# A change to a kernel

A Trainium2 kernel in raw Bass. Each change is traced through the code before it is run; then its result is given, and at the end why.

## The inputs

The reference program's inputs, by name, type and shape:

~~~text
L0_attn_inp: float32 [8, 512, 128]
L0_attn_W_logA: float32 [16, 1, 8]
L0_attn_b_logA: float32 [16, 1]
L0_attn_W_XBC: float32 [16, 136, 8]
L0_attn_b_XBC: float32 [16, 136]
L0_attn_W_gate: float32 [16, 8, 8]
L0_attn_b_gate: float32 [16, 8]
L0_attn_W_out: float32 [128, 128]
L0_attn_b_out: float32 [128]
L0_ffn_wqkv: float32 [2, 128, 1536]
L0_ffn_q_scale: float32 [2, 64]
L0_ffn_k_scale: float32 [2, 64]
L0_ffn_wo: float32 [2, 512, 128]
L0_ffn_ln_g: float32 [2, 128]
L0_ffn_ln_b: float32 [2, 128]
L0_ffn_w1: float32 [2, 128, 682]
L0_ffn_b1: float32 [2, 682]
L0_ffn_w2: float32 [2, 341, 128]
L0_ffn_b2: float32 [2, 128]
~~~

## The kernel

This version passes the check below. Parts that the changes do not touch are left out, as marked.

~~~python
from contextlib import ExitStack
import concourse.bass as bass
from concourse import mybir
F32 = mybir.dt.float32
BF16 = mybir.dt.bfloat16
ALU = mybir.AluOpType
ACT = mybir.ActivationFunctionType
AX = mybir.AxisListType
NB, T, D = 8, 512, 128
P = 128
NT = T // P
MH, CH, NS = 16, D // 16, 64
PAIRS = MH // 2
HQ = 4
XW = 160
PARTS = 80
EPS = 1e-5
HEADS, DH, WIN, DEPTH = 8, 64, 64, 2
HID = D * 4 * 2 // 3
F_QKV, F_O, F_1 = 0, 1536, 2048
F_2 = F_1 + 2 * HID
F_N = F_2 + 3 * P
C_ID, C_CAUSAL, C_MASK, C_MASK0, C_MEAN, C_NAT, C_OWN, C_SCAN, C_TAB = 0, 128, 256, 384, 512, 640, 768, 1024, 1536
C_SEL = C_TAB + 4 * NT * 64
C_NSEL = C_SEL + MH * P
C_N = C_NSEL + MH * P
W_B, W_C, W_X, W_G, W_O, W_LA, W_BB, W_BC, W_BG, W_BLA = 0, 1024, 2048, 2176, 2304, 2432, 2448, 2456, 2464, 2465
W_N = 2466
def mixer_phase(nc, x, wm, rows, consts, X1, XT):
    with ExitStack() as ctx:
        def sb(name, shape, dt=F32):
            return ctx.enter_context(nc.sbuf_tensor(name, shape, dt))
        def sem(name):
            return ctx.enter_context(nc.semaphore(name))
# ... lines 35 to 45 left out
        mean = sb("m_mean", [P, NT])
# ... lines 47 to 50 left out
        rstd = sb("m_rstd", [P, NT])
# ... lines 52 to 62 left out
        BT = sb("m_BT", [P, PAIRS, T])
        CT = sb("m_CT", [P, PAIRS, T])
        decay = sb("m_decay", [P, MH, T])
        sel_f = decay[:, 0:8, :].rearrange("p h t -> p (h t)")
        AG = sb("m_AG", [P, 4, T])
# ... lines 68 to 77 left out
        psP = [ctx.enter_context(nc.psum_tensor(f"m_ring{i}", [P, 512], F32)) for i in range(2)]
        psD = [ctx.enter_context(nc.psum_tensor(f"m_diff{i}", [P, 512], F32)) for i in range(2)]
        psG = [ctx.enter_context(nc.psum_tensor(f"m_G{i}", [P, 512], F32)) for i in range(2)]
        psY = ctx.enter_context(nc.psum_tensor("m_Y", [P, 512], F32))
        psI = ctx.enter_context(nc.psum_tensor("m_I", [P, 512], F32))
        ident = cst[:, C_ID:C_ID + P]
# ... lines 84 to 89 left out
        def counted(name, n):
            per[name] = n
            return name, sem(name), n
# ... lines 93 to 126 left out
        xT2_done = counted("m_xT2_done", 1)
        def has(eng, c, s, k=None):
            _, semaphore, n = c
            assert k is None or k > -n
            eng.wait_ge(semaphore, (s + 1) * n + (n if k is None else k))
        read_by = {"xT": (xnT_done, 1), "la": (la_done, 1), "X": (xb_done, 1), "gate": (gate_done, 1),
                   "start": (start_done, 1), "fade": (fade_done, 1), "o": (x1_done, 1), "x1T": (xT2_done, 1)}
# ... lines 134 to 136 left out
        def ring_use(name):
            i = ring.index(name)
            return i % 2, i // 2
        def ring_wait_free(eng, name, s):
            b, u = ring_use(name)
            before, k = read_by[ring[b::2][u - 1]]
            has(eng, before, s, k if u else k - before[2])
            return psP[b]
        def ring_wait_full(eng, name, s):
            b, u = ring_use(name)
            eng.wait_ge(ring_full[b], (s + 1) * uses[b] + u + 1)
            return psP[b]
        def filled(mm, name):
            mm.then_inc(ring_full[ring_use(name)[0]], 1)
# ... lines 151 to 158 left out
        def credit(eng, who):
            for _, semaphore, n in producers[who]:
                eng.sem_inc(semaphore, n)
        block = ctx.enter_context(nc.Block())
        @block.sync
        def _(sp):
            sp.dma_start(cst[:, :], consts[:, 0:C_TAB]).then_inc(s_const, 16)
            sp.dma_start(w[:, :], wm).then_inc(s_const, 16)
            sp.dma_start(sel_f, consts[:, C_SEL:C_N]).then_inc(s_const, 16)
            sp.dma_start(bias_x[:, :], rows[0:1, :].broadcast_to([P, D])).then_inc(s_const, 16)
            sp.dma_start(bias_o[:, :], rows[1:2, :].broadcast_to([P, D])).then_inc(s_const, 16)
            for s in range(NB):
                if s:
                    sp.wait_ge(s_x, 16 * s)
                sp.dma_start(X1[:, s * NT:(s + 1) * NT, :],
                             x[s].rearrange("(t p) d -> p t d", p=P)).then_inc(s_x, 16)
# ... lines 175 to 210 left out
                def intra(h):
                    g, j = h // HQ, h % HQ
                    has(pe, ag_done, s, h + 1)
                    if h == 0:
                        has(pe, xs_done, s)
                        has(pe, mix_done, s, 0)
                    for c in range(NT):
                        mm = pe.matmul(psY[32 * g:32 * g + 32, c * P:(c + 1) * P],
                                       x_spread[:, c * HQ + g, 32 * j:32 * j + 32], AG[:, h % 4, c * P:(c + 1) * P],
                                       start=(j == 0 and c == 0), stop=(j == HQ - 1), skip_group_check=True)
                    mm.then_inc(y_full[1], 1)
# ... lines 222 to 281 left out
        def _(act):
            credit(act, "act")
            act.wait_ge(s_const, 80)
            act.activation(ident_b[:, :], cst[:, C_ID:C_ID + P], ACT.Copy).then_inc(s_setup, 1)
            act.activation(nat_b[:, :], cst[:, C_NAT:C_NAT + P], ACT.Copy).then_inc(s_setup, 1)
            act.activation(causal_b[:, :, :], cst[:, C_CAUSAL:C_CAUSAL + P].unsqueeze(1).broadcast_to([P, NT, P]),
                           ACT.Copy).then_inc(s_setup, 1)
            act.activation(sel_b[:, :, :].rearrange("p h i -> p (h i)"), sel_f[:, 0:MH * P], ACT.Copy).then_inc(s_setup, 1)
            act.activation(nsel_b[:, :, :].rearrange("p h i -> p (h i)"), sel_f[:, MH * P:], ACT.Copy).then_inc(s_setup, 1)
            act.wait_ge(s_setup, 8)
            with act.Fori(0, NB) as s:
                def squares(which):
                    has(act, centred_done, s, which)
                    has(act, ve_done, s, 2 * which - 3)
                    act.activation(csq[:, :, :], centred[:, :, :], ACT.Square).then_inc(csq_done[1], 1)
                squares(1)
                bank = ring_wait_full(act, "xT", s)
                act.activation(xnT[:, :], bank[:, :], ACT.Copy).then_inc(xnT_done[1], 1)
                bank = ring_wait_full(act, "la", s)
                has(act, cum_done, s, 0)
                act.activation(log_a[:, :], bank[0:MH, :], ACT.Identity,
                               bias=w[0:MH, W_BLA:W_BLA + 1]).then_inc(la_done[1], 1)
                has(act, cum_done, s)
                has(act, diff_full, s, 0)
                act.activation(cum_parts[0:MH, :], cum[:, :], ACT.Copy).then_inc(part_done[1], 1)
                has(act, xb_done, s)
                has(act, y_full, s, 0)
                has(act, xf_done, s, 0)
                act.activation(x_spread[:, :, :].rearrange("p a (h x) -> p a h x", x=40)[:, :, :, 0:CH],
                               x_biased[:, :].rearrange("p (a h x) -> p a h x", h=HQ, x=CH),
                               ACT.Silu).then_inc(xs_done[1], 1)
                has(act, rest_done, s, 1)
                act.activation(part2[:, :], rest1[:, :], ACT.Copy).then_inc(part_done[1], 1)
                act.activation(cum_parts[32:32 + MH, :], rest1[:, :], ACT.Copy).then_inc(part_done[1], 1)
                for p in range(PAIRS):
                    for k, off, to in (("B", W_BB, BT), ("C", W_BC, CT)):
                        bank = ring_wait_full(act, f"{k}{p}", s)
                        act.activation(to[:, p, :], bank[:, :], ACT.Silu,
                                       bias=w[:, off + p:off + p + 1]).then_inc(bc_done[1], 1)
                    if p == 0:
                        has(act, rest_done, s, 2)
                        act.activation(cum_parts[64:64 + MH, :], rest2[:, :], ACT.Copy).then_inc(part_done[1], 1)
                bank = ring_wait_full(act, "gate", s)
                act.activation(gate[:, :], bank[:, :], ACT.Identity, bias=w[:, W_BG:W_BG + 1]).then_inc(gate_done[1], 1)
                bank = ring_wait_full(act, "start", s)
                act.activation(from_start[:, :], bank[:, :], ACT.Exp).then_inc(start_done[1], 1)
                bank = ring_wait_full(act, "fade", s)
                act.activation(chunk_decay[:, :, :].rearrange("p c d -> p (c d)"), bank[:, 0:(NT - 2) * D],
                               ACT.Exp).then_inc(fade_done[1], 1)
                for h in range(MH):
                    has(act, diff_full, s, h + 1)
                    act.activation(decay[:, h, :], psD[h % 2][:, :], ACT.Exp).then_inc(decay_done[1], 1)
                for i in range(6):
                    bank = ring_wait_full(act, f"Bt{i}", s)
                    act.activation(B_tok[:, i // 2, (i % 2) * 512:(i % 2) * 512 + 512], bank[:, :],
                                   ACT.Copy).then_inc(bt_done[1], 1)
                squares(2)
                bank = ring_wait_full(act, "x1T", s)
                act.activation(XT[:, bass.ds(s * T, T)], bank[:, :], ACT.Copy).then_inc(xT2_done[1], 1)
        @block.gpsimd
        def _(pool):
            credit(pool, "pool")
            pool.memset(half_neg[:, :], -0.5).then_inc(s_setup, 1)
            pool.memset(cum_parts[:, :], 0.0).then_inc(s_setup, 1)
            pool.memset(x_spread[:, :, :], 0.0).then_inc(s_setup, 1)
            pool.wait_ge(s_setup, 8)
            with pool.Fori(0, NB) as s:
                has(pool, ve_done, s, 2)
                pool.tensor_tensor(rstd[:, :], var_eps[:, :], half_neg[:, :], ALU.pow).then_inc(rstd_done[1], 1)
                pool.wait_ge(s_x, (s + 1) * 16)
                has(pool, x1_done, s, 0)
                pool.tensor_tensor(x_plus[:, :].rearrange("p (t d) -> p t d", d=D), X1[:, bass.ds(s * NT, NT), :],
                                   bias_o[:, :].unsqueeze(1).broadcast_to([P, NT, D]), ALU.add).then_inc(plus_done[1], 1)
                has(pool, ve_done, s, 4)
                pool.tensor_tensor(rstd[:, :], var_eps[:, :], half_neg[:, :], ALU.pow).then_inc(rstd_done[1], 1)
        @block.vector
        def _(dve):
# ... lines 359 to 361 left out
            with dve.Fori(0, NB) as s:
                tiles = X1[:, bass.ds(s * NT, NT), :]
                def normalise(which, out, out_done):
                    def spread(v):
                        return v.unsqueeze(2).broadcast_to([P, NT, D])
                    dve.nop(nofuse=True)
                    dve.tensor_reduce(sums[:, :], tiles, AX.X, ALU.add).then_inc(mean_done[1], 1)
                    has(dve, mean_done, s, 2 * which - 1)
                    dve.tensor_scalar(mean[:, :], sums[:, :], 1 / D, None, ALU.mult).then_inc(mean_done[1], 1)
                    has(dve, mean_done, s, 2 * which)
                    dve.tensor_tensor(centred[:, :, :], tiles, spread(mean[:, :]), ALU.subtract).then_inc(centred_done[1], 1)
                    has(dve, csq_done, s, which)
                    dve.tensor_reduce(square_sums[:, :], csq[:, :, :], AX.X, ALU.add).then_inc(ve_done[1], 1)
                    has(dve, ve_done, s, 2 * which - 1)
                    dve.tensor_scalar(var_eps[:, :], square_sums[:, :], 1 / D, EPS, ALU.mult, ALU.add).then_inc(ve_done[1], 1)
                    has(dve, rstd_done, s, which)
                    dve.tensor_tensor(out[:, :, :], centred[:, :, :], spread(rstd[:, :]), ALU.mult).then_inc(out_done[1], 1)
                dve.wait_ge(s_x, (s + 1) * 16)
                has(dve, xn2_done, s, 0)
# ... lines 381 to 440 left out
def layers_phase(nc, wf, vecs, qk_scales, consts, XT):
    with ExitStack() as ctx:
        def sb(name, shape, dt=F32):
            return ctx.enter_context(nc.sbuf_tensor(name, shape, dt))
        def ps(name):
            return ctx.enter_context(nc.psum_tensor(name, [P, 512], F32))
        def sem(name):
            return ctx.enter_context(nc.semaphore(name))
# ... lines 449 to 459 left out
        sq = sb("f_sq", [P, 2, 512])
        qk = sb("f_qk", [P, 2, 512])
# ... lines 462 to 466 left out
        qk_n = sb("f_qk_n", [P, 2 * 512])
        qT = sb("f_qT", [P, 4, P])
        kT = sb("f_kT", [P, 4, WIN + T])
        V_here = sb("f_V_here", [P, NT, HEADS, DH + 1])
        V_prev = sb("f_V_prev", [P, NT, HEADS, DH + 1])
        masked = sb("f_masked", [P, 8, P])
        top = sb("f_top", [P, 8])
        probs = sb("f_probs", [P, 8, P])
        PT = sb("f_PT", [P, 8, P])
        rden = sb("f_rden", [P, 8])
        o_tok = sb("f_o_tok", [P, 512])
        oT = sb("f_oT", [P, 4, T])
# ... lines 479 to 482 left out
        rstd = sb("f_rstd", [P, NT])
# ... lines 484 to 486 left out
        ps0, ps1, ps2, psF, psE, psO, psU, psW = (ps(f"f_bank{i}") for i in range(8))
        psS, psV = (psE, psO), (psU, psW)
        ident, mean_m = cst[:, C_ID:C_ID + P], cst[:, C_MEAN:C_MEAN + P]
        masks = [cst[:, m:m + P] for m in (C_MASK0, C_MASK)]
        def counted(name, n):
            return sem("f_" + name), n
# ... lines 493 to 495 left out
        q_full, k_full, v_full = counted("q_full", 4), counted("k_full", 4), counted("v_full", 4)
        sq_done, qk_done, v_done = counted("sq_done", 8), counted("qk_done", 8), counted("v_done", 4)
        ssq_done, cos_done, sin_done = counted("ssq_done", 8), counted("cos_done", 4), counted("sin_done", 4)
        rnorm_done, rot_done, unit_done = counted("rnorm_done", 4), counted("rot_done", 4), counted("unit_done", 4)
        tq_full, tk_full = counted("tq_full", 4), counted("tk_full", 4)
        tq_done, tk_done = counted("tq_done", 4), counted("tk_done", 4)
        sim_full = counted("sim_full", 8)
        masked_done, top_done, less_done = counted("masked_done", 8), counted("top_done", 4), counted("less_done", 4)
        probs_done = counted("probs_done", 4)
        pt_full, pt_done = counted("pt_full", 8), counted("pt_done", 8)
        pv_full, rden_done, o_done = counted("pv_full", 8), counted("rden_done", 8), counted("o_done", 8)
        ot_full, ot_done = counted("ot_full", 4), counted("ot_done", 4)
# ... lines 508 to 510 left out
        gelu_done, hid_done, y_done = counted("gelu_done", 3), counted("hid_done", 3), counted("y_done", 1)
        f_order = {"wo": (x2_done, 1), "mean": (h2c_done, 1), "var": (ve_done, 1), "rstd": (h2n_done, 1),
                   "g0": (gelu_done, 1), "g1": (gelu_done, 2), "g2": (gelu_done, 3),
                   "a0": (hid_done, 1), "a1": (hid_done, 2), "a2": (hid_done, 3), "y": (y_done, 1)}
        names = list(f_order)
        producers = {
            "pe": [q_full, k_full, v_full, tq_full, tk_full, sim_full, pt_full, pv_full, ot_full, f_full],
            "act": [hT_done, sq_done, qk_done, v_done, tq_done, tk_done, probs_done, pt_done, ot_done, h2_done,
                    h2sq_done, gelu_done],
            "dve": [ssq_done, cos_done, sin_done, masked_done, top_done, less_done, rden_done, o_done, x2_done,
                    h2c_done, ve_done, h2n_done, hid_done, y_done],
            "pool": [rnorm_done, rot_done, unit_done, rstd_done],
        }
        def credit(eng, who):
            for semaphore, n in producers[who]:
                eng.sem_inc(semaphore, n)
        def has(eng, c, G, k=None):
            l, s = G
            assert k is None or k > -c[1]
            eng.wait_ge(c[0], (l * NB + s + 1) * c[1] + (c[1] if k is None else k))
        def f_bank(eng, name, G):
            i = names.index(name)
            before, k = f_order[names[i - 1]]
            has(eng, before, G, k if i else k - before[1])
            return psF
        def f_wait(eng, name, G):
            has(eng, f_full, G, names.index(name) + 1)
            return psF
        def tile_back(l, s, t, back):
            ds, at = divmod(t - back, NT)
            if isinstance(s, int) and not 0 <= s + ds < NB:
                return None
            return (l, s + ds), at
        def seq_back(l, s, back):
            if isinstance(s, int) and not 0 <= s - back < NB:
                return None
            return l, s - back
        slots = {(2, 2): ("wo", 1), (2, 3): ("mean", 1), (3, 1): ("var", 1), (3, 2): ("rstd", 1), (3, 3): ("g0", 1),
                 (0, 1): ("g1", 2), (0, 2): ("g2", 2), (0, 3): ("a0", 2), (1, 1): ("a1", 2), (1, 2): ("a2", 2),
                 (1, 3): ("y", 2)}
        def f_slot(l, s, t, n, do):
            if (t, n) in slots:
                name, back = slots[t, n]
                G = seq_back(l, s, back)
                if G is not None:
                    do(name, G)
        def over_layers(eng, body, start=lambda l: None):
            with eng.Fori(0, DEPTH) as l:
                start(l)
                for s in (0, 1):
                    body(l, s)
                with eng.Fori(2, NB) as s:
                    body(l, s)
                for s in (NB, NB + 1):
                    body(l, s)
        def rows_of(c):
            return min(P, HID - c * P)
        block = ctx.enter_context(nc.Block())
        @block.sync
        def _(sp):
            sp.dma_start(cst[:, :], consts[:, 0:C_OWN]).then_inc(s_const, 16)
            sp.dma_start(tab[:, :, :, :].rearrange("p a t d -> p (a t d)"), consts[:, C_TAB:C_SEL]).then_inc(s_const, 16)
            with sp.Fori(0, DEPTH) as l:
                sp.wait_ge(y_done[0], l * NB + 1)
                sp.dma_start(w[:, :], wf[bass.ds(l, 1), :, :].rearrange("a p n -> (a p) n")).then_inc(s_w, 16)
                sp.dma_start(vec[:, :], vecs[bass.ds(l, 1), :, :].rearrange("a p n -> (a p) n")).then_inc(s_w, 16)
                sp.dma_start(scales[:, :, :].rearrange("p a d -> p (a d)"),
                             qk_scales[bass.ds(l, 1), :].broadcast_to([P, 2 * DH])).then_inc(s_w, 16)
        @block.tensor
        def _(pe):
# ... lines 581 to 583 left out
            def start(l):
                pe.wait_ge(s_w, (l + 1) * 48)
                for c in range(6):
                    r, at = rows_of(c % 3), (c // 3) * HID + (c % 3) * P
                    mm = pe.matmul(psF[0:r, c:c + 1], w[:, F_1 + at:F_1 + at + r], vec[:, 7:8], start=True, stop=True)
                mm.then_inc(b1_full[0], 1)
                pe.wait_ge(w1s_done[0], l + 1)
                pe.wait_ge(tab_done[0], (l + 1) * 8)
            def half(name, G):
                bank = f_bank(pe, name, G)
                if name == "wo":
                    has(pe, ot_done, G)
                    for p in range(4):
                        mm = pe.matmul(bank[:, :], w[:, F_O + p * P:F_O + (p + 1) * P], oT[:, p, :], start=(p == 0),
                                       stop=(p == 3))
                elif name == "mean":
                    has(pe, h2_done, G)
                    mm = pe.matmul(bank[:, :], mean_m, h2T[:, :], start=True, stop=True)
                elif name == "var":
                    has(pe, h2sq_done, G)
                    for t in range(NT):
                        mm = pe.matmul(bank[:, t:t + 1], h2sq[:, t * P:(t + 1) * P], mean_m[:, 0:1], start=True, stop=True)
                elif name == "rstd":
                    has(pe, rstd_done, G)
                    for t in range(NT):
                        mm = pe.matmul(bank[:, t * P:(t + 1) * P], rstd[:, t:t + 1].broadcast_to([P, P]), ident,
                                       start=True, stop=True)
                elif name == "y":
                    has(pe, hid_done, G)
                    for c in range(3):
                        r = rows_of(c)
                        mm = pe.matmul(bank[:, :], w[0:r, F_2 + c * P:F_2 + (c + 1) * P], hid[0:r, c, :],
                                       start=(c == 0), stop=(c == 2))
                else:
                    has(pe, h2n_done, G)
                    c = int(name[1])
                    r, at = rows_of(c), (HID if name[0] == "g" else 0) + c * P
                    mm = pe.matmul(bank[0:r, :], w1s[:, at:at + r], h2n[:, :], start=True, stop=True)
                mm.then_inc(f_full[0], 1)
            def body(l, s):
                for t in range(NT):
                    now, b1, b2, b3 = (tile_back(l, s, t, k) for k in range(4))
                    if b3:
                        G, u = b3
                        has(pe, o_done, G, 2 * u + 2)
                        if b1:
                            has(pe, qk_done, G, 2 * (u + 2) + 1)
                        else:
                            has(pe, ot_done, G, u)
                        for p in range(4):
                            mm = pe.transpose(ps2[:, p * P:(p + 1) * P], o_tok[:, p * P:(p + 1) * P], ident)
                        mm.then_inc(ot_full[0], 1)
                    f_slot(l, s, t, 1, half)
                    if b2:
                        G, u = b2
                        has(pe, probs_done, G, u + 1)
                        has(pe, masked_done, G, 2 * u + 2)
                        for e in range(2):
                            for p in range(4):
                                mm = pe.transpose(psS[e][:, p * P:(p + 1) * P], probs[:, e * 4 + p, :], ident)
                            mm.then_inc(pt_full[0], 1)
                    if now:
                        G, u = now
                        has(pe, hT_done, G)
                        x = hT[:, u * P:(u + 1) * P]
                        if not b2:
                            has(pe, qk_done, G, 2 * u)
                            has(pe, v_done, G, u)
                        has(pe, qk_done, G, 2 * u - 1)
                        has(pe, ot_done, G, u - 2)
                        pe.matmul(ps2[:, :], x, w[:, F_QKV:F_QKV + 512], start=True, stop=True).then_inc(q_full[0], 1)
                        has(pe, tq_done, G, u - 1)
                        pe.matmul(ps0[:, :], x, w[:, F_QKV + 512:F_QKV + 1024], start=True,
                                  stop=True).then_inc(k_full[0], 1)
                        has(pe, tk_done, G, u - 1)
                        pe.matmul(ps1[:, :], x, w[:, F_QKV + 1024:F_QKV + 1536], start=True,
                                  stop=True).then_inc(v_full[0], 1)
                    f_slot(l, s, t, 2, half)
                    if b2:
                        G, u = b2
                        has(pe, v_done, G, u + 1)
                        for e in range(2):
                            has(pe, pt_done, G, 2 * u + e + 1)
                            has(pe, o_done, G, 2 * u + e - 1)
                            for p in range(4):
                                for win, V in enumerate((V_prev, V_here)):
                                    r = slice(win * WIN, (win + 1) * WIN)
                                    mm = pe.matmul(psV[e][r, p * (DH + 1):(p + 1) * (DH + 1)], PT[:, e * 4 + p, r],
                                                   V[:, u, 2 * p + e, :], start=True, stop=True)
                            mm.then_inc(pv_full[0], 1)
                    if b1:
                        G, u = b1
                        has(pe, unit_done, G, u + 1)
                        if now:
                            has(pe, qk_done, G, 2 * (u + 1) + 2)
                            has(pe, v_done, G, u + 2)
                        else:
                            has(pe, tk_done, G, u)
                        for p in range(4):
                            mm = pe.transpose(ps0[:, p * P:(p + 1) * P], qk_n[:, p * P:(p + 1) * P], ident)
                        mm.then_inc(tq_full[0], 1)
                        for p in range(4):
                            mm = pe.transpose(ps1[:, p * P:(p + 1) * P], qk_n[:, 512 + p * P:512 + (p + 1) * P], ident)
                        mm.then_inc(tk_full[0], 1)
                    f_slot(l, s, t, 3, half)
                    if b1:
                        G, u = b1
                        has(pe, tq_done, G, u + 1)
                        has(pe, tk_done, G, u + 1)
                        for e in range(2):
                            r = slice(e * DH, (e + 1) * DH)
                            has(pe, pt_done, G, 2 * u + e - 1)
                            pe.nop(nofuse=True)
                            for p in range(4):
                                for win in range(2):
                                    at = u * P + win * WIN
                                    mm = pe.matmul(psS[e][win * WIN:(win + 1) * WIN, p * P:(p + 1) * P],
                                                   qT[r, p, win * WIN:(win + 1) * WIN], kT[r, p, at:at + P],
                                                   start=True, stop=True)
                            mm.then_inc(sim_full[0], 1)
            over_layers(pe, body, start)
        @block.scalar
        def _(act):
            credit(act, "act")
            act.wait_ge(s_setup, 7)
            def start(l):
                act.wait_ge(y_done[0], l * NB + 1)
                act.wait_ge(s_w, (l + 1) * 48)
                act.activation(w1s[:, :], w[:, F_1:F_1 + 2 * HID], ACT.Copy, scale=vec[:, 6:7]).then_inc(w1s_done[0], 1)
            def shifted(dst, G, done):
                act.activation(dst[0:64, :], XT[0:64, bass.ds(G[1] * T, T)], ACT.Copy)
                act.activation(dst[64:P, 1:T], XT[64:P, bass.ds(G[1] * T, T - 1)],
                               ACT.Copy).then_inc(done[0], 1)
            def half(name, G):
                if name == "wo":
                    has(act, x2_done, G)
                    has(act, h2c_done, G, 0)
                    shifted(h2T, G, h2_done)
                elif name == "mean":
                    has(act, h2c_done, G)
                    act.activation(h2sq[:, :], h2c[:, :], ACT.Square).then_inc(h2sq_done[0], 1)
                elif name[0] == "g":
                    bank, c = f_wait(act, name, G), int(name[1])
                    r = rows_of(c)
                    has(act, hid_done, G, 0)
                    act.activation(gelu[0:r, c, :], bank[0:r, :], ACT.Gelu, bias=b1s[0:r, 3 + c:4 + c]).then_inc(gelu_done[0], 1)
            def body(l, s):
                for t in range(NT):
                    now, b1, b2, b3 = (tile_back(l, s, t, k) for k in range(4))
                    if now and t == 0:
                        G, _ = now
                        has(act, v_full, G, 0)
                        shifted(hT, G, hT_done)
                    if b3:
                        G, u = b3
                        has(act, ot_full, G, u + 1)
                        act.activation(oT[:, :, u * P:(u + 1) * P], ps2[:, :].rearrange("p (a b) -> p a b", a=4),
                                       ACT.Copy).then_inc(ot_done[0], 1)
                    f_slot(l, s, t, 1, half)
                    if b2:
                        G, u = b2
                        has(act, pv_full, G, 2 * u)
                        for e in range(2):
                            has(act, pt_full, G, 2 * u + e + 1)
                            act.activation(PT[:, e * 4:e * 4 + 4, :], psS[e][:, :].rearrange("p (a b) -> p a b", a=4),
                                           ACT.Copy).then_inc(pt_done[0], 1)
                    if now:
                        G, u = now
                        for i, (bank, full) in enumerate(((ps2, q_full), (ps0, k_full))):
                            has(act, full, G, u + 1)
                            has(act, ssq_done, G, 2 * u - 1)
                            act.activation(sq[:, i, :], bank[:, :], ACT.Square).then_inc(sq_done[0], 1)
                            has(act, sin_done, G, u)
                            act.activation(qk[:, i, :], bank[:, :], ACT.Copy).then_inc(qk_done[0], 1)
                        has(act, v_full, G, u + 1)
                        heads = ps1[:, :].rearrange("p (h d) -> p h d", d=DH)
                        act.activation(V_prev[WIN:P, u, :, 0:DH], heads[0:WIN, :, :], ACT.Copy)
                        if u < NT - 1:
                            act.activation(V_prev[0:WIN, u + 1, :, 0:DH], heads[WIN:P, :, :], ACT.Copy)
                        act.activation(V_here[:, u, :, 0:DH], heads, ACT.Copy).then_inc(v_done[0], 1)
                    f_slot(l, s, t, 2, half)
                    if b1:
                        G, u = b1
                        has(act, sim_full, G, 2 * u)
                        has(act, tq_full, G, u + 1)
                        act.activation(qT[:, :, :], ps0[:, :].rearrange("p (a b) -> p a b", a=4),
                                       ACT.Copy).then_inc(tq_done[0], 1)
                        has(act, tk_full, G, u + 1)
                        act.activation(kT[:, :, WIN + u * P:WIN + (u + 1) * P], ps1[:, :].rearrange("p (a b) -> p a b", a=4),
                                       ACT.Copy).then_inc(tk_done[0], 1)
                    f_slot(l, s, t, 3, half)
                    if b1:
                        G, u = b1
                        has(act, less_done, G, u + 1)
                        has(act, pt_full, G, 2 * u)
                        act.activation(probs[:, :, :], masked[:, :, :], ACT.Exp).then_inc(probs_done[0], 1)
            over_layers(act, body, start)
        @block.gpsimd
        def _(pool):
            credit(pool, "pool")
            for n, (part, value) in enumerate((
                    (half_neg[:, :], -0.5), (hT[64:P, 0:1], 0.0), (h2T[64:P, 0:1], 0.0), (kT[:, :, 0:WIN], 0.0),
                    (V_prev[0:WIN, 0, :, 0:DH], 0.0), (V_prev[:, :, :, DH:DH + 1], 1.0),
                    (V_here[:, :, :, DH:DH + 1], 1.0))):
                pool.memset(part, value).then_inc(s_setup, 1)
                pool.wait_ge(s_setup, n + 1)
            def half(name, G):
                if name == "var":
                    has(pool, ve_done, G)
                    has(pool, h2n_done, G, 0)
                    pool.tensor_tensor(rstd[:, :], var_eps[:, :], half_neg[:, 0:NT], ALU.pow).then_inc(rstd_done[0], 1)
            def body(l, s):
                for t in range(NT):
                    now = tile_back(l, s, t, 0)
                    f_slot(l, s, t, 1, half)
                    if now:
                        G, u = now
                        has(pool, ssq_done, G, 2 * u + 2)
                        has(pool, unit_done, G, u)
                        pool.tensor_tensor(rnorm[:, :], ssq_c[:, :], half_neg[:, :], ALU.pow).then_inc(rnorm_done[0], 1)
                        has(pool, sin_done, G, u + 1)
                        has(pool, tk_full, G, u)
                        pool.tensor_tensor(qk_n[:, :], by_cos[:, :], by_sin[:, :], ALU.add).then_inc(rot_done[0], 1)
                        has(pool, rot_done, G, u + 1)
                        has(pool, rnorm_done, G, u + 1)
                        heads = qk_n[:, :].rearrange("p (h d) -> p h d", d=DH)
                        pool.tensor_tensor(heads, heads, rnorm[:, :].unsqueeze(2).broadcast_to([P, 2 * HEADS, DH]),
                                           ALU.mult).then_inc(unit_done[0], 1)
            over_layers(pool, body)
        @block.vector
        def _(dve):
# ... lines 815 to 817 left out
            def start(l):
# ... lines 819 to 826 left out
                r = rows_of(2)
                b1 = vec[:, 0:6].rearrange("p (a c) -> p a c", c=3)
                b1_to = b1s[:, :].rearrange("p (a c) -> p a c", c=3)
                b1_ps = psF[:, 0:6].rearrange("p (a c) -> p a c", c=3)
                dve.tensor_tensor(b1_to[:, :, 0:2], b1_ps[:, :, 0:2], b1[:, :, 0:2], ALU.add).then_inc(tab_done[0], 1)
                dve.tensor_tensor(b1_to[0:r, :, 2:3], b1_ps[0:r, :, 2:3], b1[0:r, :, 2:3], ALU.add).then_inc(tab_done[0], 1)
                dve.wait_ge(tab_done[0], (l + 1) * 8)
            def cols(G):
                return bass.ds(G[1] * T, T)
            def half(name, G):
                if name == "wo":
                    bank = f_wait(dve, name, G)
                    x = XT[:, cols(G)]
                    dve.tensor_tensor(x, bank[:, :], x, ALU.add).then_inc(x2_done[0], 1)
                elif name == "mean":
                    bank = f_wait(dve, name, G)
                    dve.tensor_tensor(h2c[:, :], h2T[:, :], bank[:, :], ALU.subtract).then_inc(h2c_done[0], 1)
                elif name == "var":
                    bank = f_wait(dve, name, G)
                    dve.tensor_scalar(var_eps[:, :], bank[:, 0:NT], EPS, None, ALU.add).then_inc(ve_done[0], 1)
                elif name == "rstd":
                    bank = f_wait(dve, name, G)
                    dve.tensor_tensor(h2n[:, :], bank[:, :], h2c[:, :], ALU.mult).then_inc(h2n_done[0], 1)
                elif name[0] == "a":
                    bank, c = f_wait(dve, name, G), int(name[1])
                    r = rows_of(c)
                    dve.scalar_tensor_tensor(out=hid[0:r, c, :], in0=bank[0:r, :], scalar=b1s[0:r, c:c + 1],
                                             in1=gelu[0:r, c, :], op0=ALU.add, op1=ALU.mult).then_inc(hid_done[0], 1)
                elif name == "y":
                    bank = f_wait(dve, name, G)
                    x = XT[:, cols(G)]
                    has(dve, x2_done, G)
                    dve.scalar_tensor_tensor(out=x, in0=bank[:, :], scalar=vec[:, 8:9], in1=x, op0=ALU.add,
                                             op1=ALU.add).then_inc(y_done[0], 1)
            def body(l, s):
                for t in range(NT):
                    now, b1, b2, _ = (tile_back(l, s, t, k) for k in range(4))
                    f_slot(l, s, t, 1, half)
                    f_slot(l, s, t, 2, half)
                    if now:
                        G, u = now
                        has(dve, qk_done, G, 2 * u + 2)
                        has(dve, rot_done, G, u)
                        q = qk[:, :, :].rearrange("p i (h d) -> p i h d", d=DH)
                        to = by_sin[:, :].rearrange("p (i h d) -> p i h d", i=2, d=DH)
                        tabs = sin_t[:, u, :, :].unsqueeze(2).broadcast_to([P, 2, HEADS, DH])
                        dve.tensor_tensor(by_cos[:, :].rearrange("p (i h d) -> p i h d", i=2, d=DH), q,
                                          cos_t[:, u, :, :].unsqueeze(2).broadcast_to([P, 2, HEADS, DH]),
                                          ALU.mult).then_inc(cos_done[0], 1)
                        dve.tensor_tensor(to[:, :, :, 0:32], q[:, :, :, 32:64], tabs[:, :, :, 0:32], ALU.mult)
                        dve.tensor_tensor(to[:, :, :, 32:64], q[:, :, :, 0:32], tabs[:, :, :, 32:64],
                                          ALU.mult).then_inc(sin_done[0], 1)
                        has(dve, sq_done, G, 2 * u + 2)
                        dve.tensor_reduce(ssq[:, :], sq[:, :, :].rearrange("p i (h d) -> p (i h) d", d=DH), AX.X,
                                          ALU.add).then_inc(ssq_done[0], 1)
                        has(dve, ssq_done, G, 2 * u + 1)
                        has(dve, rnorm_done, G, u)
                        dve.tensor_scalar(ssq_c[:, :], ssq[:, :], 1e-24, None, ALU.max).then_inc(ssq_done[0], 1)
                    if b2:
                        G, u = b2
                        has(dve, ot_full, G, u)
                        for e in range(2):
                            has(dve, pv_full, G, 2 * u + e + 1)
                            pv = psV[e][:, 0:4 * (DH + 1)].rearrange("p (a d) -> p a d", d=DH + 1)
                            dve.reciprocal(rden[:, e * 4:e * 4 + 4], pv[:, :, DH]).then_inc(rden_done[0], 1)
                        for e in range(2):
                            has(dve, rden_done, G, 2 * u + e + 1)
                            pv = psV[e][:, 0:4 * (DH + 1)].rearrange("p (a d) -> p a d", d=DH + 1)
                            dve.tensor_tensor(o_tok[:, :].rearrange("p (a e d) -> p a e d", e=2, d=DH)[:, :, e, :],
                                              pv[:, :, 0:DH], rden[:, e * 4:e * 4 + 4].unsqueeze(2).broadcast_to([P, 4, DH]),
                                              ALU.mult).then_inc(o_done[0], 1)
                    f_slot(l, s, t, 3, half)
                    if b1:
                        G, u = b1
                        has(dve, probs_done, G, u)
                        for e in range(2):
                            has(dve, sim_full, G, 2 * u + e + 1)
                            dve.tensor_tensor(masked[:, e * 4:e * 4 + 4, :], psS[e][:, :].rearrange("p (a b) -> p a b", a=4),
                                              masks[min(u, 1)].unsqueeze(1).broadcast_to([P, 4, P]),
                                              ALU.add).then_inc(masked_done[0], 1)
                        has(dve, masked_done, G, 2 * u + 2)
                        dve.tensor_reduce(top[:, :], masked[:, :, :], AX.X, ALU.max).then_inc(top_done[0], 1)
                        has(dve, top_done, G, u + 1)
                        dve.tensor_tensor(masked[:, :, :], masked[:, :, :], top[:, :].unsqueeze(2).broadcast_to([P, 8, P]),
                                          ALU.subtract).then_inc(less_done[0], 1)
            over_layers(dve, body, start)
def output_phase(nc, consts, X1, XT, out):
    with ExitStack() as ctx:
        ident = ctx.enter_context(nc.sbuf_tensor("o_ident", [P, P], F32))
        back = ctx.enter_context(nc.sbuf_tensor("o_back", [P, 2, T], F32))
        banks = [ctx.enter_context(nc.psum_tensor(f"o_bank{i}", [P, 512], F32)) for i in range(2)]
        s_id, s_copied, s_turned, s_added, s_out = (ctx.enter_context(nc.semaphore("o_" + n)) for n in
# ... lines 919 to 921 left out
        def _(sp):
            sp.dma_start(ident[:, :], consts[:, C_ID:C_ID + P]).then_inc(s_id, 16)
            with sp.Fori(0, NB) as s:
                sp.wait_ge(s_added, s + 3)
                sp.dma_start(out[bass.ds(s, 1)].rearrange("a (t p) d -> p (a t) d", p=P),
                             X1[:, bass.ds(s * NT, NT), :]).then_inc(s_out, 16)
            sp.wait_ge(s_out, 16 * NB)
        @block.scalar
        def _(act):
            act.sem_inc(s_copied, 2)
            with act.Fori(0, NB // 2) as pair:
                for b in range(2):
                    s = pair * 2
                    act.wait_ge(s_turned, s + b + 1)
                    act.activation(back[:, b, :], XT[:, bass.ds((s + b) * T, T)], ACT.Copy).then_inc(s_copied, 1)
        @block.tensor
        def _(pe):
            pe.sem_inc(s_turned, 2)
            pe.wait_ge(s_id, 16)
            with pe.Fori(0, NB // 2) as pair:
                for b in range(2):
                    s = pair * 2
                    pe.wait_ge(s_copied, s + b + 3)
                    pe.wait_ge(s_added, s + b + 1)
                    for t in range(NT):
                        mm = pe.transpose(banks[b][:, t * P:(t + 1) * P], back[:, b, t * P:(t + 1) * P], ident[:, :])
                    mm.then_inc(s_turned, 1)
        @block.vector
        def _(dve):
            dve.sem_inc(s_added, 2)
            with dve.Fori(0, NB // 2) as pair:
                for b in range(2):
                    s = pair * 2
                    dve.wait_ge(s_turned, s + b + 3)
                    x = X1[:, bass.ds((s + b) * NT, NT), :]
                    dve.tensor_tensor(x, banks[b][:, :].rearrange("p (t d) -> p t d", d=D), x, ALU.add).then_inc(s_added, 1)
def program(nc, x, wm, rows, wf, vecs, qk_scales, consts, out):
    with ExitStack() as top:
        X1 = top.enter_context(nc.sbuf_tensor("X1", [P, NB * NT, D], F32))
        XT = top.enter_context(nc.sbuf_tensor("XT", [P, NB * T], F32))
        mixer_phase(nc, x, wm, rows, consts, X1, XT)
        layers_phase(nc, wf, vecs, qk_scales, consts, XT)
        output_phase(nc, consts, X1, XT, out)
# ... lines 965 to 989 left out
    half = np.arange(0, DH, 2, dtype=f)
# ... lines 991 to 1002 left out
def kernel(**inputs):
# ... lines 1004 to 1017 left out
        half = slice((h % 2) * NS, (h % 2) * NS + NS)
# ... lines 1019 to 1042 left out
    args = [nc.dram_tensor(k, v.shape, mybir.dt.from_np(v.dtype), kind="ExternalInput").ap() for k, v in arrays.items()]
    out = nc.dram_tensor("out", (NB, T, D), F32, kind="ExternalOutput").ap()
# ... lines 1045 to 1048 left out
~~~

## The check

Each version is built for the chip and then run in the instruction-level simulator with its race detector on. The run must end, and the outputs must be finite and agree with the reference within bounds. A version can fail by a data race, a semaphore race, a deadlock, NaN or inf, wrong values, a read of memory that it has not written, or a refusal by the build. The simulator fills memory that was never written with NaN and refuses most reads of bytes that still belong to an earlier tile.

## Change 1, to the kernel above

~~~diff
--- before.py
+++ after.py
@@ -545,9 +545,9 @@
             if isinstance(s, int) and not 0 <= s - back < NB:
                 return None
             return l, s - back
-        slots = {(2, 2): ("wo", 1), (2, 3): ("mean", 1), (3, 1): ("var", 1), (3, 2): ("rstd", 1), (3, 3): ("g0", 1),
-                 (0, 1): ("g1", 2), (0, 2): ("g2", 2), (0, 3): ("a0", 2), (1, 1): ("a1", 2), (1, 2): ("a2", 2),
-                 (1, 3): ("y", 2)}
+        slots = {(2, 2): ("wo", 1), (2, 3): ("mean", 1), (3, 1): ("var", 1), (3, 2): ("rstd", 1),
+                 (0, 1): ("g0", 2), (0, 2): ("g1", 2), (0, 3): ("g2", 2),
+                 (1, 1): ("a0", 2), (1, 2): ("a1", 2), (1, 3): ("a2", 2), (2, 1): ("y", 2)}
         def f_slot(l, s, t, n, do):
             if (t, n) in slots:
                 name, back = slots[t, n]
@@ -622,26 +622,8 @@
                 mm.then_inc(f_full[0], 1)
             def body(l, s):
                 for t in range(NT):
-                    now, b1, b2, b3 = (tile_back(l, s, t, k) for k in range(4))
-                    if b3:
-                        G, u = b3
-                        has(pe, o_done, G, 2 * u + 2)
-                        if b1:
-                            has(pe, qk_done, G, 2 * (u + 2) + 1)
-                        else:
-                            has(pe, ot_done, G, u)
-                        for p in range(4):
-                            mm = pe.transpose(ps2[:, p * P:(p + 1) * P], o_tok[:, p * P:(p + 1) * P], ident)
-                        mm.then_inc(ot_full[0], 1)
+                    now, b1, b2 = (tile_back(l, s, t, k) for k in range(3))
                     f_slot(l, s, t, 1, half)
-                    if b2:
-                        G, u = b2
-                        has(pe, probs_done, G, u + 1)
-                        has(pe, masked_done, G, 2 * u + 2)
-                        for e in range(2):
-                            for p in range(4):
-                                mm = pe.transpose(psS[e][:, p * P:(p + 1) * P], probs[:, e * 4 + p, :], ident)
-                            mm.then_inc(pt_full[0], 1)
                     if now:
                         G, u = now
                         has(pe, hT_done, G)
@@ -649,16 +631,37 @@
                         if not b2:
                             has(pe, qk_done, G, 2 * u)
                             has(pe, v_done, G, u)
-                        has(pe, qk_done, G, 2 * u - 1)
-                        has(pe, ot_done, G, u - 2)
-                        pe.matmul(ps2[:, :], x, w[:, F_QKV:F_QKV + 512], start=True, stop=True).then_inc(q_full[0], 1)
                         has(pe, tq_done, G, u - 1)
                         pe.matmul(ps0[:, :], x, w[:, F_QKV + 512:F_QKV + 1024], start=True,
                                   stop=True).then_inc(k_full[0], 1)
                         has(pe, tk_done, G, u - 1)
                         pe.matmul(ps1[:, :], x, w[:, F_QKV + 1024:F_QKV + 1536], start=True,
                                   stop=True).then_inc(v_full[0], 1)
+                        has(pe, ot_done, G, u - 2)
+                        pe.matmul(ps2[:, :], x, w[:, F_QKV:F_QKV + 512], start=True, stop=True).then_inc(q_full[0], 1)
+                    if b2:
+                        G, u = b2
+                        has(pe, probs_done, G, u + 1)
+                        for e in range(2):
+                            for p in range(4):
+                                mm = pe.transpose(psS[e][:, p * P:(p + 1) * P], probs[:, e * 4 + p, :], ident)
+                            mm.then_inc(pt_full[0], 1)
                     f_slot(l, s, t, 2, half)
+                    if b1:
+                        G, u = b1
+                        has(pe, unit_done, G, u + 1)
+                        if now:
+                            has(pe, qk_done, G, 2 * (u + 1) + 1)
+                        else:
+                            has(pe, tk_done, G, u)
+                        for p in range(4):
+                            mm = pe.transpose(ps0[:, p * P:(p + 1) * P], qk_n[:, p * P:(p + 1) * P], ident)
+                        mm.then_inc(tq_full[0], 1)
+                        if now:
+                            has(pe, v_done, G, u + 2)
+                        for p in range(4):
+                            mm = pe.transpose(ps1[:, p * P:(p + 1) * P], qk_n[:, 512 + p * P:512 + (p + 1) * P], ident)
+                        mm.then_inc(tk_full[0], 1)
                     if b2:
                         G, u = b2
                         has(pe, v_done, G, u + 1)
@@ -671,20 +674,6 @@
                                     mm = pe.matmul(psV[e][r, p * (DH + 1):(p + 1) * (DH + 1)], PT[:, e * 4 + p, r],
                                                    V[:, u, 2 * p + e, :], start=True, stop=True)
                             mm.then_inc(pv_full[0], 1)
-                    if b1:
-                        G, u = b1
-                        has(pe, unit_done, G, u + 1)
-                        if now:
-                            has(pe, qk_done, G, 2 * (u + 1) + 2)
-                            has(pe, v_done, G, u + 2)
-                        else:
-                            has(pe, tk_done, G, u)
-                        for p in range(4):
-                            mm = pe.transpose(ps0[:, p * P:(p + 1) * P], qk_n[:, p * P:(p + 1) * P], ident)
-                        mm.then_inc(tq_full[0], 1)
-                        for p in range(4):
-                            mm = pe.transpose(ps1[:, p * P:(p + 1) * P], qk_n[:, 512 + p * P:512 + (p + 1) * P], ident)
-                        mm.then_inc(tk_full[0], 1)
                     f_slot(l, s, t, 3, half)
                     if b1:
                         G, u = b1
@@ -701,6 +690,16 @@
                                                    qT[r, p, win * WIN:(win + 1) * WIN], kT[r, p, at:at + P],
                                                    start=True, stop=True)
                             mm.then_inc(sim_full[0], 1)
+                    if b2:
+                        G, u = b2
+                        has(pe, o_done, G, 2 * u + 2)
+                        if now:
+                            has(pe, qk_done, G, 2 * (u + 2) + 2)
+                        else:
+                            has(pe, ot_done, G, u)
+                        for p in range(4):
+                            mm = pe.transpose(ps2[:, p * P:(p + 1) * P], o_tok[:, p * P:(p + 1) * P], ident)
+                        mm.then_inc(ot_full[0], 1)
             over_layers(pe, body, start)
         @block.scalar
         def _(act):
@@ -729,17 +728,27 @@
                     act.activation(gelu[0:r, c, :], bank[0:r, :], ACT.Gelu, bias=b1s[0:r, 3 + c:4 + c]).then_inc(gelu_done[0], 1)
             def body(l, s):
                 for t in range(NT):
-                    now, b1, b2, b3 = (tile_back(l, s, t, k) for k in range(4))
+                    now, b1, b2 = (tile_back(l, s, t, k) for k in range(3))
                     if now and t == 0:
                         G, _ = now
-                        has(act, v_full, G, 0)
+                        has(act, q_full, G, 0)
                         shifted(hT, G, hT_done)
-                    if b3:
-                        G, u = b3
-                        has(act, ot_full, G, u + 1)
-                        act.activation(oT[:, :, u * P:(u + 1) * P], ps2[:, :].rearrange("p (a b) -> p a b", a=4),
-                                       ACT.Copy).then_inc(ot_done[0], 1)
                     f_slot(l, s, t, 1, half)
+                    if now:
+                        G, u = now
+                        for i, (half_of, bank, full) in enumerate(((1, ps0, k_full), (None, ps1, v_full), (0, ps2, q_full))):
+                            has(act, full, G, u + 1)
+                            if half_of is not None:
+                                has(act, sin_done, G, u)
+                                act.activation(qk[:, half_of, :], bank[:, :], ACT.Copy).then_inc(qk_done[0], 1)
+                                has(act, ssq_done, G, 2 * u - 1)
+                                act.activation(sq[:, half_of, :], bank[:, :], ACT.Square).then_inc(sq_done[0], 1)
+                            else:
+                                heads = bank[:, :].rearrange("p (h d) -> p h d", d=DH)
+                                act.activation(V_prev[WIN:P, u, :, 0:DH], heads[0:WIN, :, :], ACT.Copy)
+                                if u < NT - 1:
+                                    act.activation(V_prev[0:WIN, u + 1, :, 0:DH], heads[WIN:P, :, :], ACT.Copy)
+                                act.activation(V_here[:, u, :, 0:DH], heads, ACT.Copy).then_inc(v_done[0], 1)
                     if b2:
                         G, u = b2
                         has(act, pv_full, G, 2 * u)
@@ -747,20 +756,6 @@
                             has(act, pt_full, G, 2 * u + e + 1)
                             act.activation(PT[:, e * 4:e * 4 + 4, :], psS[e][:, :].rearrange("p (a b) -> p a b", a=4),
                                            ACT.Copy).then_inc(pt_done[0], 1)
-                    if now:
-                        G, u = now
-                        for i, (bank, full) in enumerate(((ps2, q_full), (ps0, k_full))):
-                            has(act, full, G, u + 1)
-                            has(act, ssq_done, G, 2 * u - 1)
-                            act.activation(sq[:, i, :], bank[:, :], ACT.Square).then_inc(sq_done[0], 1)
-                            has(act, sin_done, G, u)
-                            act.activation(qk[:, i, :], bank[:, :], ACT.Copy).then_inc(qk_done[0], 1)
-                        has(act, v_full, G, u + 1)
-                        heads = ps1[:, :].rearrange("p (h d) -> p h d", d=DH)
-                        act.activation(V_prev[WIN:P, u, :, 0:DH], heads[0:WIN, :, :], ACT.Copy)
-                        if u < NT - 1:
-                            act.activation(V_prev[0:WIN, u + 1, :, 0:DH], heads[WIN:P, :, :], ACT.Copy)
-                        act.activation(V_here[:, u, :, 0:DH], heads, ACT.Copy).then_inc(v_done[0], 1)
                     f_slot(l, s, t, 2, half)
                     if b1:
                         G, u = b1
@@ -772,6 +767,11 @@
                         act.activation(kT[:, :, WIN + u * P:WIN + (u + 1) * P], ps1[:, :].rearrange("p (a b) -> p a b", a=4),
                                        ACT.Copy).then_inc(tk_done[0], 1)
                     f_slot(l, s, t, 3, half)
+                    if b2:
+                        G, u = b2
+                        has(act, ot_full, G, u + 1)
+                        act.activation(oT[:, :, u * P:(u + 1) * P], ps2[:, :].rearrange("p (a b) -> p a b", a=4),
+                                       ACT.Copy).then_inc(ot_done[0], 1)
                     if b1:
                         G, u = b1
                         has(act, less_done, G, u + 1)
@@ -860,9 +860,8 @@
                                              op1=ALU.add).then_inc(y_done[0], 1)
             def body(l, s):
                 for t in range(NT):
-                    now, b1, b2, _ = (tile_back(l, s, t, k) for k in range(4))
+                    now, b1, b2 = (tile_back(l, s, t, k) for k in range(3))
                     f_slot(l, s, t, 1, half)
-                    f_slot(l, s, t, 2, half)
                     if now:
                         G, u = now
                         has(dve, qk_done, G, 2 * u + 2)
@@ -882,6 +881,7 @@
                         has(dve, ssq_done, G, 2 * u + 1)
                         has(dve, rnorm_done, G, u)
                         dve.tensor_scalar(ssq_c[:, :], ssq[:, :], 1e-24, None, ALU.max).then_inc(ssq_done[0], 1)
+                    f_slot(l, s, t, 2, half)
                     if b2:
                         G, u = b2
                         has(dve, ot_full, G, u)
~~~

### Trace

1. Hunks in order.
 - `slots`: shifts g0 to (0,1), g1, g2, a0, a1 and a2 one place later, and y to (2,1); bank psF.
 - PE: drops the b3 block and the early b2 transposes. In `now` the order becomes k (ps0), v (ps1), q (ps2). The q_full matmul loses `has(pe, qk_done, G, 2 * u - 1)`, and the probs transposes lose `masked_done`. The q/k transposes move before PV, and the ps0 wait becomes `2 * (u + 1) + 1`. The o_tok transposes into ps2 move to the end, under b2.
 - ACT: hT waits on q_full. The `now` block precedes the PT copies and takes k, v, q; Copy (qk_done) now precedes Square (sq_done). The oT copy moves to after slot 3.
 - DVE: slot 2 moves after `now`.

2. psF order. The names still run wo, mean, var, rstd, g0 to g2, a0 to a2, y. At body s, wo at (2,2) serves s-1 and y at (2,1) serves s-2, so y(s-2) is issued before wo(s-1), as `f_order` needs. g2(s-2) runs at (0,3) and reads h2n, which rstd(s-1) overwrites only at (3,2). The order of reuse holds.

3. Does dropping `masked_done` expose psE/psO? The transposes still have `has(pe, probs_done, G, u + 1)`. Exp waits `less_done`; on DVE that increment follows `has(dve, masked_done, G, 2 * u + 2)`. Both mask adds, the DVE readers of psS, are therefore ordered through probs_done.

4. V buffers: V writes no longer follow `has(act, pv_full, G, 2 * u)`. At t=1 the v copy writes V_here[1], V_prev[1] and half of V_prev[2]. The previous sequence's tile 2 was read by PV at t=0, ahead of v's matmul on PE. Matmuls complete in program order on TensorE, by the Trainium skill's TensorE page, and ACT waits `v_full`, so that read is over. hT waits on q_full at count 0 of the sequence; q is now the last reader of hT per tile, so that also holds.

5. Deadlock. At t, PE issues slot 1, k, v, q, probs transposes, slot 2, q/k transposes, PV, slot 3, sim, o_tok transposes.
 - ACT needs k, v and q, then pt_full, then tq/tk_full, then ot_full, then less_done: the same sequence.
 - DVE `now` needs ACT's qk and sq only, then slot 2, then pv_full. PE's o_done wait ahead of the o_tok transposes comes after its PV and sim increments.
 - PE slot 3 (a2) needs hid_done 2, from DVE slot 2, which needs PE slot 2: earlier.
 - mean at (2,3) needs h2_done from ACT slot 2, which needs x2_done from DVE slot 2: earlier.

 No cycle appears.

6. Does the swap of Copy and Square leave readers of ps2 and ps0 uncovered? Formerly qk_done was raised after Square on the same bank, so one count covered both reads. Now the text reads:
 `act.activation(qk[:, half_of, :], bank[:, :], ACT.Copy).then_inc(qk_done[0], 1)` then `act.activation(sq[:, half_of, :], bank[:, :], ACT.Square).then_inc(sq_done[0], 1)`.
 For tile u, qk_done 2u+1 is the k copy and 2u+2 the q copy. ACT is FIFO, so 2u+2 covers the k Square but not the q Square. No printed PE wait names sq_done, so each overwrite needs an indirect chain.

7. o_tok transposes into ps2 at iteration t (tile t-2). They wait qk_done for the q copy of tile t, and `has(pe, o_done, G, 2 * u + 2)`. DVE raises those o_done counts after its `now` block, which holds `has(dve, sq_done, G, 2 * u + 2)` for tile t. The q Square is therefore over before the ps2 transposes. With `now` absent, ps2 has no newer q. This overwrite is ordered.

8. q matmul of tile t into ps2 for t≥2 in the first sequence: `has(pe, ot_done, G, u - 2)`, for example t=3 asks for one oT copy (tile 0). That copy, at t=2, follows tile 2's Square on ACT. For t=2 the count is 0, but the preceding ps2 transposes do not exist until the end of t=2, so ps2 still holds tile 1's q. The b2 skip of `not b2` also drops that wait at t=2. PE's other waits before q(2) include tq_done 1 and tk_done 1; those copies on ACT come at t=1, after tile 1's q Square, so q(2) is ordered.

9. First sequence, t=1: b2 is None, so PE waits `qk_done` at 2u = 2 and `v_done` at 1, then tq_done 0, tk_done 0 and ot_done -1, which credits satisfy. qk_done 2 is tile 0's q copy. Tile 0's q Square of ps2 is the next ACT instruction, raising only sq_done. Slot 1 at t=1, a0 with back 2, is skipped for s=0. q(1) thus overwrites ps2 with nothing ordering it after that Square. The k and v matmuls in between only give time, not an order.

10. ps0 in steady state. At t, the q transposes of tile t-1 wait `has(pe, unit_done, G, u + 1)` and `has(pe, qk_done, G, 2 * (u + 1) + 1)`, which is 2t+1: only the k copy of tile t. The k Square still reads ps0. Can another PE wait cover it?
 - unit_done concerns tile t-1, on Pool.
 - probs_done of tile t-2 was raised at the end of iteration t-1.
 - Slot 2 names wait, among others, gelu (ACT slot 1), hid (DVE slot 1), rstd (after DVE slot 1) or ot_done from the earlier iteration, all before the k Square.
 - v_done comes only after these ps0 transposes, before ps1.

 Concretely at t=1: PE passes at qk_done 3, while ACT, with ssq_done 1 already reached, starts Square of ps0. The old count, +2, with Square first covered it. This repeats for every tile with both b1 and now.

11. Consequence of the overlap: the Trainium skill's PSUM page says a TensorE write with a ScalarE read of one bank and quadrant at once is a collision, with wrong data for the reader. ps0 and ps2 are full 128-partition banks, so both overwrites meet it.

12. Weighing. Buffer reuse, V, masks, psF and progress hold. Two overwrites are unordered: ps2 at the first sequence's t=1 (met first, though separated by two matmuls) and ps0 at every q transpose with both b1 and now, where both engines are released by the same k copy. Wrong values could follow, but the race is met first. The forecast is a data race on a PSUM bank between TensorE writes and ScalarE's Square.

Verdict before the run: it fails with a data race (chance of passing: 4 in 100).

### Result

The version failed with a data race.

~~~text
PsumBankConflict: PSUM bank conflict (core 0): PE WRITE(f_bank2) and the earlier Activation READ(f_bank2) both use PSUM bank 2, partitions 0-31, and nothing orders them: the earlier instruction is Activation instruction #423 and engine PE is only synchronized with Activation instructions through #422.
Prior Instruction I-2518 : ACT Activation wait:S[f_ssq_done]>=R[Activation_tmp_2506] out=[dt.float32@f_sq_set:[[1024, 128], [1, 512]]] in=[dt.float32@f_bank2_set:[[512, 128], [1, 512]], 0, 1, 0] func=ActivationFunctionType.Square  update:S[f_sq_done]++1
Current Instruction I-1222 :  PE Matmult wait:S[f_ot_done]>=R[PE_tmp_1200] out=[dt.float32@f_bank2_set:[[512, 128], [1, 512]]] in=[dt.float32@f_w_set:[[3114, 128], [1, 512]], dt.float32@f_hT_set+128:[[512, 128], [1, 128]]] start_tensor_calc=True stop_tensor_calc=True tile_size=(128, 128) tile_position=(0, 0)  update:S[f_q_full]++1
~~~

## Trying a fix

Step 9 found this fault: Activation #423 is the Square of f_bank2 (ps2), #422 the Copy before it, and I-1222 the q matmul. Step 10's ps0 overwrite shares the slip. PE must wait for sq_done at both places, so Copy can stay ahead of Square.

~~~diff
--- before.py
+++ after.py
@@ -630,5 +630,5 @@
                         x = hT[:, u * P:(u + 1) * P]
                         if not b2:
-                            has(pe, qk_done, G, 2 * u)
+                            has(pe, sq_done, G, 2 * u)
                             has(pe, v_done, G, u)
                         has(pe, tq_done, G, u - 1)
@@ -652,5 +652,5 @@
                         has(pe, unit_done, G, u + 1)
                         if now:
-                            has(pe, qk_done, G, 2 * (u + 1) + 1)
+                            has(pe, sq_done, G, 2 * (u + 1) + 1)
                         else:
                             has(pe, tk_done, G, u)
~~~

Each Square follows its Copy on ACT, so the same counts on sq_done cover both reads. At t=1 count 2 includes tile 0's q Square; 2t+1 includes tile t's k Square. These Squares need only the earlier tile's ssq_done and sin_done, so no cycle appears. Later increments follow the counted ones. Bank ps2 at later tiles is ordered through o_done. A hidden fault in the reordered slots remains the main risk. Chance of passing: 88 in 100.

The patched version passed the check.

The run confirms that the reported race is gone and no other shows, though not on a chip. Cures; neither hunk ran alone. The first also holds tile 1's k matmul behind tile 0's q Square, an overlap given up.

"PE must wait" is too strong: an increment on a later ACT compute instruction that does not itself need the overwrite serves too, such as `v_done` of the same tile for the k Square. "need only" omits `k_full` and `q_full`. "through o_done" misses tile 2 of the first sequence, which `tq_done` orders.

## Why change 1 failed

The rule is the check's: a TensorE write needs an order after every earlier ScalarE read of the same bank and partitions. The Trainium skill's PSUM page agrees: a TensorE write and a ScalarE read in one bank and quadrant at once collide and the reader gets wrong data. Before the change `qk_done` rose after both reads. A chip has no order either; whether the accesses overlap in time there is not run.

The trace in hindsight. Steps 9 and 10 decided it, on the swap found in step 6, and they hold. Step 4 names V_prev[1] whole, where the copy at t=1 writes only its rows from `WIN` on. Step 5's "only" leaves out that DVE's `now` block also waits for Pool's `rot_done` and `rnorm_done` of the earlier tile. Neither slip changes the finding of its step.
The first result settles the ps2 overwrite of step 9. The ps0 overwrite of step 10 was not reached by that run, and the patched version mends it in the same try, so no run reports it; it rests on the code. The pass bears out the findings of steps 2 to 5 on reuse and progress for the version as patched.

To carry over. When two reads of one PSUM bank on ACT are swapped and only one of their semaphores guards reuse of the bank, check for every PE write that waits on it that the count waited for is raised by the last read or after it, or that another wait orders the write after that read.
